# A change to a kernel

A Trainium2 kernel in raw Bass. Each change is traced through the code before it is run; then its result is given, and at the end why.

## The inputs

From the reference program:

~~~python
kernel_name = 'mk_adaln_attn_ffn_d1_seqx_r8_91f478'
~~~

The reference program's inputs, by name, type and shape:

~~~text
x: float32 [128, 32, 512]
cond_128: float32 [128, 128]
fside_S_0: float32 [32]
L0_cond_weight: float32 [32, 8, 9]
L0_cond_c_weight: float32 [32, 128]
L0_attn_q_codes: int32 [512, 4096]
L0_attn_q_scales: float32 [4, 4096]
L0_attn_k_codes: int32 [512, 1024]
L0_attn_k_scales: float32 [4, 1024]
L0_attn_v_codes: int32 [512, 1024]
L0_attn_v_scales: float32 [4, 1024]
L0_attn_o_codes: int32 [4096, 512]
L0_attn_o_scales: float32 [32, 512]
L0_cond2_W0: float32 [128, 128]
L0_cond2_b0: float32 [128]
L0_cond2_W1: float32 [128, 128]
L0_cond2_b1: float32 [128]
L0_cond2_W2: float32 [128, 8]
L0_cond2_b2: float32 [8]
L0_cond2_weight: float32 [8, 32, 32, 1]
L0_cond2_bias_k: float32 [8, 32]
L0_ffn_base_W: float32 [512, 512]
L0_ffn_gate_W: float32 [28, 512]
L0_ffn_lora_A: float32 [28, 8, 512]
L0_ffn_lora_B: float32 [28, 512, 8]
~~~

## The kernel

This version passes the check below. Parts that the changes do not touch are left out, as marked.

~~~python
from contextlib import ExitStack
import concourse.bass as bass
from concourse import mybir
F32 = mybir.dt.float32
F16 = mybir.dt.float16
BF16 = mybir.dt.bfloat16
I32 = mybir.dt.int32
U32 = mybir.dt.uint32
ALU = mybir.AluOpType
ACT = mybir.ActivationFunctionType
AX = mybir.AxisListType
P = 128
B, S, D = 128, 32, 512
TOKENS = B * S
TILES = TOKENS // P
TB = P // S
KT = D // P
CHUNK = 512
CHUNKS = TOKENS // CHUNK
# ... lines 20 to 26 stand in the diff
LT = LB + TAPS - 1
XTILES = 8
WKV, WQ, WO = 2 * KT * HD, KT * RF * HD, RF * D
WCODES = WKV + WQ + WO
PIECE = 1024
PIECES = WCODES // PIECE
FSCALE = 64.0
TINY = 1e-12
SM_SCALE = float(HD) ** -0.5
EXPERTS, RANK, LORA = 28, 8, 2.0
ER = EXPERTS * RANK
EH = ER // 2
GL = EXPERTS + ER
COND_K = 8
PASSES = ((0, 0), (0, 1), (1, 0))
class Rows:
    def __init__(self, nc):
        def dram(name, shape, dt=F16):
            return nc.dram_tensor(name, shape, dt, kind="Internal").ap()
        self.aggb = dram("aggb_rows", [B, S], F32)
        self.aggw = dram("aggw_rows", [B, 2, S * S])
# ... lines 48 to 54 stand in the diff
        banks = ctx.enter_context(nc.psum_tensor("banks", [P, 8, 512], F32))
        bank = [banks[:, n] for n in range(8)]
        accT = ctx.enter_context(nc.sbuf_tensor("accT", [P, NT, TOKENS], F32))
        hT = ctx.enter_context(nc.sbuf_tensor("hT", [P, CHUNKS, KT, 2, CHUNK], F16))
# ... lines 59 to 62 left out
class HeadWeights:
    def __init__(self, nc, c):
        def sb(name, shape, dt=F32):
            return c.enter_context(nc.sbuf_tensor(name, shape, dt))
        def sem(name):
            return c.enter_context(nc.semaphore(name))
        self.kv = sb("w_kv", [P, 2, WKV], F16)
# ... lines 70 to 76 stand in the diff
        self.rope_k = sb("rope_k", [P, 2, 2, S])
        self.cos2 = sb("cos2", [P, S])
        self.sin2 = sb("sin2", [P, S])
        self.mask_b = sb("mask_b", [P, CT * RF, S], BF16)
        self.ident = sb("ident", [P, P])
# ... lines 82 to 96 stand in the diff
        self.wait_piece(pool, g, 0)
        pool.tensor_scalar(self.kv[:, g % 2], self.codes[:, 0], -8.0, 1.0, ALU.add, ALU.mult).then_inc(self.piece_done, 1)
    def make_qo(self, pool, g, j):
        self.wait_piece(pool, g, j)
        dst = self.q[:, g % 2, (j - 1) * PIECE:j * PIECE] if j < 3 else self.o[:, g % 2, (j - 3) * PIECE:(j - 2) * PIECE]
        return pool.tensor_scalar(dst, self.codes[:, j % 2], -8.0, 1.0, ALU.add, ALU.mult).then_inc(self.piece_done, 1)
    def make_rope(self, pool, g):
        last_q = self.scales[:, g, 0:RF, KT - 1:KT].broadcast_to([P, RF, S])
        last_k = self.scales[:, g, K_ROW, KT - 1:KT].broadcast_to([P, S])
        for which, t in enumerate((self.cos2, self.sin2)):
            pool.tensor_tensor(self.rope_q[:, g % 2, which], t[:].unsqueeze(1).broadcast_to([P, RF, S]), last_q, ALU.mult)
            ins = pool.tensor_tensor(self.rope_k[:, g % 2, which], t[:], last_k, ALU.mult)
        return ins
def prepare_and_convolve(nc, c, a, bank, accT, hT, w, rows):
    def sb(name, shape, dt=F32):
        return c.enter_context(nc.sbuf_tensor(name, shape, dt))
    def sem(name):
        return c.enter_context(nc.semaphore(name))
    def sems(name, n):
        return [sem(f"{name}{m}") for m in range(n)]
    UNITS = KT * CGROUPS
    BLOCKS = P // LB
    HALF = P // 2
    xT = accT[:].rearrange("p n t -> p (n t)").rearrange("p (k g j b) -> p k g j b", k=KT, g=CGROUPS, j=BLOCKS)
    band = sb("band", [P, CGROUPS, CG, LT])
    h_f = sb("h_f", [P, 2, CG, P])
# ... lines 123 to 132 stand in the diff
    att = sb("att", [P, COND_K])
    att_T = sb("att_T", [COND_K, B])
    stat = sb("stat", [P, 4])
    agg_sb = sb("agg_sb", [P, S * S + S])
# ... lines 137 to 146 stand in the diff
    params_loaded = sem("params_loaded")
    kern_loaded = sem("kern_loaded")
    ident_loaded = sem("ident_loaded")
    band_loaded = sem("band_loaded")
    x_loaded = [sems(f"x_loaded{k}", CGROUPS) for k in range(KT)]
# ... lines 152 to 167 left out
    f_loaded = sems("f_loaded", 2)
    f_hi = sem("f_hi")
# ... lines 170 to 179 stand in the diff
    hT_hi = sem("hT_hi")
    hT_ready = sem("hT_ready")
# ... lines 182 to 195 left out
    def _(sp):
# ... lines 197 to 209 left out
        for dst, src in ((w.scales, a["scales"]), (w.cos2, a["cos2"]), (w.sin2, a["sin2"]), (mask_f, a["mask"])):
# ... lines 211 to 219 left out
        def store_f(m):
            _, dst, parts, cols = f_pieces[m]
# ... lines 222 to 233 left out
            load_f(j)
        for m in range(PIECES - 2, len(f_pieces)):
# ... lines 236 to 245 stand in the diff
    def _(pe):
        def conv(n):
# ... lines 248 to 258 left out
            for j in range(4):
                lo, hi = max(LB * j - PAD, 0), min(LB * j - PAD + LT, HALF)
                m0 = lo - (LB * j - PAD)
                pe.matmul(out[:, :, lo:hi], xT[:, k, g, j0 + j], band[:, g, :, m0:m0 + hi - lo], start=j == 0, stop=False,
                          skip_group_check=True)
# ... lines 264 to 273 left out
        def turn(t):
            u, half = t // 2, t % 2
            if t == 0:
                pe.wait_ge(ident_loaded, 16)
            pe.wait_ge(h_added, 2 * u + 2)
            if t >= 3:
                pe.wait_ge(hT_ready, t - 2)
            for s in range(4):
                mm = pe.transpose(bank[3 + t % 3][:, s * P:(s + 1) * P], h_f[:, u % 2, 4 * half + s], w.ident[:])
            mm.then_inc(hT_psum, 1)
# ... lines 284 to 301 left out
        for n in range(2 * UNITS):
# ... lines 303 to 308 left out
            if n in (4, 5):
# ... lines 310 to 312 left out
                m = n - 4
                pe.matmul(bank[7 - m], att_T[:], kern[:, 512 * m:512 * (m + 1)], start=True, stop=True).then_inc(agg_psum, 1)
# ... lines 315 to 323 stand in the diff
    def _(dve):
        def add_ctx(n):
# ... lines 326 to 350 left out
        def tables(m):
# ... lines 352 to 361 left out
            elif m == 4:
                dve.wait_ge(scale_step, 2)
                dve.tensor_tensor(w.scales[:], w.scales[:], w.ratios[:], ALU.add).then_inc(scale_step, 1)
            elif m < 5 + NKV // 2:
                dve.wait_ge(scale_step, 3)
                heads = slice(2 * (m - 5), 2 * (m - 4))
                dve.reciprocal(recips[:, heads], w.scales[:, heads]).then_inc(scale_step, 1)
# ... lines 369 to 390 stand in the diff
            dve.scalar_tensor_tensor(out=agg_hl[:, 1, cols], in0=agg_sb[:, cols], scalar=FSCALE, in1=agg_hl[:, 0, cols],
                                     op0=ALU.mult, op1=ALU.subtract).then_inc(agg_low, 1)
        def f_lows(m):
            _, _, parts, cols = f_pieces[m]
# ... lines 395 to 402 left out
        for n in range(2 * UNITS):
# ... lines 404 to 409 left out
            if n in (5, 6):
                m = n - 5
                dve.wait_ge(agg_psum, m + 1)
                dve.tensor_copy(agg_sb[:, 512 * m:512 * (m + 1)], bank[7 - m]).then_inc(agg_done, 1)
            if n == 7:
                dve.wait_ge(agg_psum, 3)
# ... lines 416 to 426 stand in the diff
                f_lows((n - 13) // 2)
        for t in range(2 * UNITS - 3, 2 * UNITS):
# ... lines 429 to 431 left out
        for n, (bias, src) in enumerate(((b0, bank[7]), (b1, bank[6]))):
# ... lines 433 to 456 left out
def attention_and_ffn(nc, c, a, banks, accT, hT, w, rows, out):
    def sb(name, shape, dt=F32):
        return c.enter_context(nc.sbuf_tensor(name, shape, dt))
    def sem(name):
        return c.enter_context(nc.semaphore(name))
    def sems(name, n):
        return [sem(f"{name}{m}") for m in range(n)]
    STEPS = NKV * CHUNKS
    FIRST = (0, 0, 0)
# ... lines 466 to 475 stand in the diff
    stats = sb("stats", [P, 3, CT * RF])
    o_hl = sb("o_hl", [P, 2, RF, CHUNK], F16)
    w_ready = sem("w_ready")
    mixw_zeroed = sem("mixw_zeroed")
    q_psum = sems("q_psum", RF)
# ... lines 481 to 483 left out
    v_psum = sem("v_psum")
    v_scaled = sem("v_scaled")
    scores_psum = sem("scores_psum")
    mask_written = sem("mask_written")
    pv_psum = sems("pv_psum", TB)
    o_psum = sems("o_psum", NT)
    o_scaled = sems("o_scaled", NT)
    k_moved = sem("k_moved")
    k_cos_done = sem("k_cos_done")
    k_sin_done = sem("k_sin_done")
# ... lines 494 to 504 stand in the diff
    exp_done = sem("exp_done")
    sum_done = sem("sum_done")
    inv_done = sem("inv_done")
    probs = sem("probs")
# ... lines 509 to 519 left out
    aggb = hT[:, 4:6].rearrange("p c k a t -> p (c k a t)").bitcast(F32)
    x_f = hT[:, 6:8].rearrange("p c k a t -> p (c k a t)").bitcast(F32).rearrange("p (t d) -> p t d", d=D)
    x_hl = w.q[:, 0].rearrange("p (n h d) -> p n h d", n=2, h=2)
# ... lines 523 to 536 stand in the diff
    mixw_loaded = sem("mixw_loaded")
    aggb_loaded = sem("aggb_loaded")
    iota_loaded = sem("iota_loaded")
    x_loaded = sems("xt_loaded", XTILES)
# ... lines 541 to 562 left out
    s_bank, kv_bank = banks[:, 6], banks[:, 7]
# ... lines 564 to 576 left out
    def at(step):
        return step[0] * CHUNKS + step[1]
# ... lines 579 to 585 left out
    def table(t, parts=slice(0, P)):
# ... lines 587 to 589 left out
    def _(sp):
        def wait_chunk(ch):
# ... lines 592 to 594 left out
            sp.wait_ge(v_psum, KT * (STEPS - CHUNKS + ch + 1))
        x_rows = a["x"].rearrange("(t p) l -> t p l", p=P)
        out_rows = out.rearrange("(t p) l -> t p l", p=P)
        def load_x(t):
            sp.dma_start(tile_of(t), x_rows[t]).then_inc(x_loaded[t % XTILES], 16)
# ... lines 600 to 620 stand in the diff
            g, ch, _ = i
            if g < NKV - 1:
                return
            if ch == 1:
                sp.dma_start(iota[:], a["iota"].partition_broadcast(P)).then_inc(iota_loaded, 16)
# ... lines 626 to 634 left out
            elif ch == 6:
                load_mixw(1)
                wait_chunk(5)
                sp.dma_start(aggb, rows.aggb.rearrange("b s -> (b s)").partition_broadcast(P)).then_inc(aggb_loaded, 16)
        def load_mixw(h):
# ... lines 640 to 662 stand in the diff
        for t in range(TILES - 1):
            store(t)
# ... lines 665 to 672 left out
    def _(pe):
        def project_q(n, tile, kt):
            if kt:
                pe.wait_ge(q_scaled[tile], 3 * at(n) + kt)
# ... lines 677 to 685 stand in the diff
                mm = pe.matmul(banks[:, tile], w.q[:, n[2], kt * RF * HD + tile * HD:kt * RF * HD + (tile + 1) * HD],
                               hT[:, n[1], kt, hp], start=kt == 0 and hp == 0, stop=hp == 1, skip_group_check=True)
            mm.then_inc(q_psum[tile], 1)
        def project_k(n, kt):
            if kt:
                pe.wait_ge(k_scaled, 3 * at(n) + kt)
            else:
                if n[1] == 0 and n[0]:
                    pe.wait_ge(w_ready, n[0])
                if at(n):
                    pe.wait_ge(v_moved, at(n))
            for hp in range(2):
                mm = pe.matmul(kv_bank, w.kv[:, n[2], kt * HD:(kt + 1) * HD], hT[:, n[1], kt, hp],
                               start=kt == 0 and hp == 0, stop=hp == 1, skip_group_check=True)
            mm.then_inc(k_psum, 1)
        def project_v(n, kt):
            if kt:
# ... lines 703 to 717 stand in the diff
            if at(i) == 0:
                pe.matmul(s_bank, w.ident_b[:], w.mask_b[:].rearrange("p n s -> p (n s)"), start=True, stop=False,
                          skip_group_check=True)
            for j in range(CT):
                for b in range(TB):
                    t = j * P + b * S
                    mm = pe.matmul(s_bank[b * S:(b + 1) * S, j * P:(j + 1) * P], k_f[:, 0, t:t + S], q_f[:, :, t:t + S],
                                   start=False, stop=j == CT - 1, skip_group_check=True)
            mm.then_inc(scores_psum, 1)
        def values(p, blocks):
            if blocks[0] == 0:
                if at(p):
# ... lines 730 to 739 stand in the diff
            for j in range(CT):
                for m, (vp, pp) in enumerate(PASSES):
                    for b in blocks:
                        block_rows = slice(b * S, (b + 1) * S)
                        mm = pe.matmul(pv_bank(p, b)[:, j * P:(j + 1) * P], v_hl[block_rows, p[1] % 2, vp, j],
                                       pT_hl[block_rows, pp, j * P:(j + 1) * P], start=j == 0 and m == 0, stop=m == 2, skip_group_check=True)
                        if j == CT - 1 and m == 2:
                            mm.then_inc(pv_psum[b], 1)
        def output(p, tile, h):
            if h:
# ... lines 750 to 756 stand in the diff
            for op in range(2):
                mm = pe.matmul(o_bank(tile), w.o[:, p[2], h * D + tile * P:h * D + (tile + 1) * P], o_hl[:, op, h],
                               start=h == 0 and op == 0, stop=op == 1, skip_group_check=True)
            mm.then_inc(o_psum[tile], 1)
        def transpose_acc(t):
# ... lines 762 to 768 left out
            for k in range(KT):
                mm = pe.transpose(xT_bank[:, k * P:(k + 1) * P], accT[:, k, t * P:(t + 1) * P], w.ident[:])
# ... lines 771 to 829 left out
        def lora_transpose(t):
# ... lines 831 to 835 left out
            for h in range(2):
                mm = pe.transpose(loraT_bank[:, h * P:(h + 1) * P], lora[:, t % 2, h * EH:(h + 1) * EH], w.ident[:])
            mm.then_inc(loraT_psum, 1)
        def lora_out(t):
# ... lines 840 to 842 left out
            for h in range(2):
                for i, (lp, wp) in enumerate(PASSES):
                    mm = pe.matmul(base_bank(t), loraT[:, t % 2, lp, h], lb[:, wp, h], start=False,
                                   stop=h == 1 and i == 2, skip_group_check=True)
            mm.then_inc(ffn_psum, 1)
# ... lines 848 to 923 stand in the diff
        project_k(FIRST, 0)
        project_q(FIRST, 1, 0)
        project_q(FIRST, 0, 1)
# ... lines 927 to 935 left out
        project_q(FIRST, 3, 2)
        project_q(FIRST, 1, 3)
        project_k(FIRST, 3)
# ... lines 939 to 953 stand in the diff
        scores(LAST)
        output(PRIOR, 0, 2)
# ... lines 956 to 1025 left out
    @block.vector
    def _(dve):
# ... lines 1028 to 1039 stand in the diff
        def turn_cos(n, pair):
# ... lines 1041 to 1064 stand in the diff
        def write_mask(i):
            if at(i):
# ... lines 1067 to 1078 left out
        def softmax_T(i):
            dve.wait_ge(probs, at(i) + 1)
            if at(i):
                dve.wait_ge(p_ready, at(i))
            dve.transpose(pT[:], sc[:]).then_inc(probs_T, 1)
        def out_low(p, b):
            dve.wait_ge(out_hi[b], at(p) + 1)
            hi, lo = (o_hl[:, part].rearrange("p h (j b q) -> p b j h q", b=TB, q=S)[:, b] for part in range(2))
            dve.tensor_tensor(lo, pv_bank(p, b).rearrange("p (j h q) -> p j h q", h=RF, q=S), hi, ALU.subtract).then_inc(out_ready[b], 1)
# ... lines 1088 to 1148 left out
        def finish(t):
# ... lines 1150 to 1152 left out
            dve.scalar_tensor_tensor(out=res[:, t % 2], in0=base_bank(t), scalar=1 / FSCALE, in1=tile_of(t),
                                     op0=ALU.mult, op1=ALU.add).then_inc(res_done, 1)
        def body(n, i, p, r):
# ... lines 1156 to 1214 stand in the diff
        scores_T(LAST)
        softmax_max(LAST)
# ... lines 1217 to 1265 left out
        for c in range(2):
# ... lines 1267 to 1269 left out
            dve.scalar_tensor_tensor(out=res[:, t % 2, half(c)], in0=end_bank(c), scalar=1 / FSCALE, in1=tile_of(t)[:, half(c)],
                                     op0=ALU.mult, op1=ALU.add).then_inc(res_done, 1)
    @block.gpsimd
    def _(pool):
        def rotate_k_sin(n):
# ... lines 1275 to 1282 stand in the diff
            ins.then_inc(k_sin_done, 1)
        def rotate_k_cos(n):
            pool.wait_ge(k_sin_done, at(n) + 1)
            pool.tensor_tensor(by_s(k_f[:, 0]), by_s(k_f[:, 0]), table(w.rope_k[:, n[2], 0]), ALU.mult).then_inc(k_cos_done, 1)
        def add_k(n):
# ... lines 1288 to 1299 stand in the diff
                               ALU.subtract).then_inc(shifted, 1)
        def normalize(i):
            pool.wait_ge(inv_done, at(i) + 1)
            pool.tensor_tensor(by_s(sc[:]), by_s(sc[:]), stats[:, 2].unsqueeze(2).broadcast_to([P, CT * RF, S]),
# ... lines 1304 to 1322 stand in the diff
        def dequantize(i):
            g, ch, _ = i
            if g == NKV - 1:
                if ch in (3, 4):
                    for tile in range(RF):
                        pool.wait_ge(q_psum[tile], KT * at(i))
                    pool.wait_ge(k_psum, KT * at(i))
                    pool.wait_ge(v_psum, KT * at(i))
                    pool.memset(part[ch - 1].bitcast(F32), 0.0).then_inc(mixw_zeroed, 1)
                return
            if ch == 0:
                if g:
                    pool.wait_ge(v_psum, KT * CHUNKS * g)
                w.make_kv(pool, g + 1)
            elif 2 <= ch < 6:
                if ch == 2 and g:
                    for tile in range(RF):
                        pool.wait_ge(q_psum[tile], KT * CHUNKS * g)
                if ch == 4 and g:
                    for tile in range(NT):
                        pool.wait_ge(o_psum[tile], RF * CHUNKS * g)
                w.make_qo(pool, g + 1, ch - 1)
            elif ch == 6:
                w.make_rope(pool, g + 1).then_inc(w_ready, 1)
        def x_low(t):
            pool.wait_ge(xs_hi, t + 1)
            pool.tensor_tensor(x_hl[:, t % 2, 1], tile_of(t), x_hl[:, t % 2, 0], ALU.subtract).then_inc(xs_ready, 1)
        def y_low(t):
            pool.wait_ge(y_hi, t + 1)
            pool.tensor_tensor(y_hl[:, t % 2, 1], y_f[:, t % 2], y_hl[:, t % 2, 0], ALU.subtract).then_inc(y_ready, 1)
# ... lines 1353 to 1383 stand in the diff
        p_high(LAST)
# ... lines 1385 to 1392 left out
    def _(act):
# ... lines 1394 to 1399 stand in the diff
                act.wait_ge(scores_psum, at(n))
            act.activation(k_f[:, 0], kv_bank, ACT.Copy).then_inc(k_moved, 1)
        def scale_o(p, tile, h):
            act.wait_ge(o_psum[tile], RF * at(p) + h + 1)
            act.activation(o_bank(tile), o_bank(tile), ACT.Copy, scale=w.ratios[:, p[0], RF + tile, h:h + 1]).then_inc(o_scaled[tile], 1)
        def out_high(p, b):
            act.wait_ge(pv_psum[b], at(p) + 1)
            hi = o_hl[:, 0].rearrange("p h (j b q) -> p b j h q", b=TB, q=S)[:, b]
            act.activation(hi, pv_bank(p, b).rearrange("p (j h q) -> p j h q", h=RF, q=S), ACT.Copy).then_inc(out_hi[b], 1)
# ... lines 1409 to 1414 stand in the diff
        def y_high(t):
            act.wait_ge(y_added, t + 1)
            act.activation(y_hl[:, t % 2, 0], y_f[:, t % 2], ACT.Copy).then_inc(y_hi, 1)
# ... lines 1418 to 1420 left out
        def lora_high(t):
            act.wait_ge(loraT_psum, t + 1)
            act.activation(loraT[:, t % 2, 0], loraT_bank.rearrange("p (h t) -> p h t", h=2), ACT.Copy).then_inc(loraT_hi, 1)
# ... lines 1424 to 1466 stand in the diff
                scale_q(n, 2, 2)
            if p:
                scale_o(p, 2, 2)
# ... lines 1470 to 1475 stand in the diff
        scale_q(FIRST, 0, 1)
        scale_q(FIRST, 2, 0)
        scale_q(FIRST, 1, 1)
        scale_q(FIRST, 0, 2)
        scale_q(FIRST, 3, 1)
        scale_q(FIRST, 1, 2)
        scale_q(FIRST, 2, 1)
        scale_q(FIRST, 3, 2)
# ... lines 1484 to 1496 stand in the diff
        scale_o(PRIOR, 1, 2)
        x_high(1)
        exp(LAST)
# ... lines 1500 to 1545 left out
def kernel(**inputs):
# ... lines 1547 to 1550 left out
    def cols(codes, perm=None):
        n = codes.shape[1] // NKV
        return codes.reshape(KT, P, NKV, n).transpose(2, 1, 0, 3).reshape(NKV, P, KT * n)
    def split_dims(m, heads):
        return m.reshape(m.shape[0], heads, HD // 2, 2).transpose(0, 1, 3, 2).reshape(m.shape[0], -1)
    codes = np.concatenate([
        cols(split_dims(i["L0_attn_k_codes"], NKV)), cols(i["L0_attn_v_codes"]),
        cols(split_dims(i["L0_attn_q_codes"], 32)),
        i["L0_attn_o_codes"].reshape(NKV, RF, P, D).transpose(0, 2, 1, 3).reshape(NKV, P, RF * D)], axis=2)
# ... lines 1560 to 1566 stand in the diff
    band = np.zeros((CG, LB, CGROUPS, CG, LT), np.float32)
    taps = i["L0_cond_weight"].reshape(CGROUPS, CG, CG, TAPS).transpose(2, 0, 1, 3)
    for at in range(LB):
        band[:, at, :, :, at:at + TAPS] = taps[..., ::-1]
    t, s = np.arange(S)[:, None], np.arange(S)[None, :]
    arrays = {
        "x": i["x"].reshape(TOKENS, D),
        "xT": i["x"].reshape(B, CGROUPS, CG, KT, P // LB, LB).transpose(2, 5, 3, 1, 4, 0).reshape(P, KT, CGROUPS, P // LB, B),
        "band": band.reshape(P, CGROUPS, CG, LT),
        "params": np.concatenate([
# ... lines 1577 to 1584 stand in the diff
        "scales": scales,
        "base_T": i["L0_ffn_base_W"].T.reshape(KT, P, D).transpose(1, 0, 2),
# ... lines 1587 to 1593 left out
        "mask": np.tile(np.where(t > s, np.float32(-1e30), np.float32(0)), (TB, 1)),
# ... lines 1595 to 1603 left out
~~~

## The check

Each version is built for the chip and then run in the instruction-level simulator with its race detector on. The run must end, and the outputs must be finite and agree with the reference within bounds. A version can fail by a data race, a semaphore race, a deadlock, NaN or inf, wrong values, a read of memory that it has not written, or a refusal by the build. The simulator fills memory that was never written with NaN and refuses most reads of bytes that still belong to an earlier tile.

## Change 1, to the kernel above

~~~diff
--- before.py
+++ after.py
@@ -20,7 +20,7 @@
 CT = CHUNK // P
 NKV, RF, HD = 8, 4, 128
 NT = D // P
-ROWS, K_ROW = RF + NT + 1, RF + NT
+ROWS, K_ROW, V_ROW = RF + NT + 2, RF + NT, RF + NT + 1
 TAPS, PAD, CGROUPS = 9, 4, 4
 CG = S // CGROUPS
 LB = P // CG
@@ -48,7 +48,6 @@
         self.base = dram("base_rows", [P, 2, KT, D])
         self.gl = dram("gl_rows", [P, 2, KT, GL])
         self.lb = dram("lb_rows", [EH, 2, 2, D])
-        self.vt = dram("vt_rows", [NKV, KT * HD], F32)
 def layer(nc, a, out):
     rows = Rows(nc)
     with ExitStack() as ctx:
@@ -70,7 +69,6 @@
         self.q = sb("w_q", [P, 2, WQ], F16)
         self.o = sb("w_o", [P, 2, WO], F16)
         self.codes = sb("codes", [P, 2, PIECE], I32)
-        self.v_table = sb("v_table", [P, 2, KT, HD])
         self.scales = sb("scales", [P, NKV, ROWS, KT])
         self.ratios = sb("ratios", [P, NKV, ROWS, KT])
         self.rope_q = sb("rope_q", [P, 2, 2, RF, S])
@@ -82,15 +80,12 @@
         self.ident_b = sb("ident_b", [P, P], BF16)
         self.codes_loaded = [sem(f"codes_loaded{n}") for n in range(2)]
         self.piece_done = sem("piece_done")
-        self.v_table_loaded = sem("v_table_loaded")
     def load_piece(self, sp, a, g, j):
         if j >= 2:
             sp.wait_ge(self.piece_done, PIECES * g + j - 1)
         elif g:
             sp.wait_ge(self.piece_done, PIECES * g - j)
         sp.dma_start(self.codes[:, j % 2], a["codes"][g, :, j * PIECE:(j + 1) * PIECE]).then_inc(self.codes_loaded[j % 2], 16)
-    def load_v_table(self, sp, rows, g):
-        sp.dma_start(self.v_table[:, g % 2].rearrange("p k d -> p (k d)"), rows.vt[g].partition_broadcast(P)).then_inc(self.v_table_loaded, 16)
     def wait_piece(self, pool, g, j):
         pool.wait_ge(self.codes_loaded[j % 2], 16 * ((PIECES + 1 - j % 2) // 2 * g + j // 2 + 1))
     def make_kv(self, pool, g):
@@ -123,10 +118,10 @@
     params = sb("params", [P, a["params"].shape[1]])
     at = 0
     parts = []
-    for cols in (B, P, 1, S, S, P, 1, COND_K, COND_K, NKV * KT):
+    for cols in (B, P, 1, S, S, P, 1, COND_K, COND_K):
         parts.append(params[:, at:at + cols])
         at += cols
-    cond_T, w0, b0, cw_T, fside, w1, b1, w2, b2, v_scales = parts
+    cond_T, w0, b0, cw_T, fside, w1, b1, w2, b2 = parts
     kern = sb("kern", [COND_K, S * S + S])
     ctx_sb = sb("ctx_sb", [P, S])
     hid = sb("hid", [P, 2, B])
@@ -137,10 +132,6 @@
     mask_f = sb("mask_f", [P, S])
     recips = sb("recips", [P, NKV, ROWS, KT])
     agg_hl = sb("agg_hl", [P, 2, S * S], F16)
-    v_inv = sb("v_inv", [P, NKV, KT])
-    v_ratios = sb("v_ratios", [P, NKV, KT])
-    v_mask = sb("v_mask", [P, NKV, KT])
-    v_rows = sb("v_rows", [NKV * KT, HD])
     f_src = sb("f_src", [P, 2, 512])
     f_hl = sb("f_hl", [P, 2, 2, 512], F16)
     zeroed = sem("zeroed")
@@ -170,10 +161,6 @@
     f_low = sem("f_low")
     f_stored = sems("f_stored", 2)
     scale_step = sem("scale_step")
-    v_step = sem("v_step")
-    v_rows_psum = sem("v_rows_psum")
-    v_rows_done = sem("v_rows_done")
-    v_rows_stored = sem("v_rows_stored")
     conv_psum = sem("conv_psum")
     h_added = sem("h_added")
     hT_psum = sem("hT_psum")
@@ -236,10 +223,7 @@
             store_f(m)
             if m + 2 < len(f_pieces):
                 load_f(m + 2)
-        sp.wait_ge(v_rows_done, 1)
-        sp.dma_start(rows.vt.rearrange("g (k d) -> (g k) d", d=HD), v_rows[:]).then_inc(v_rows_stored, 16)
         sp.wait_ge(agg_stored, 32)
-        sp.wait_ge(v_rows_stored, 16)
         for m in range(2):
             sp.wait_ge(f_stored[m], 16 * len(f_pieces) // 2)
     @block.tensor
@@ -315,9 +299,6 @@
             if n == 6:
                 pe.wait_ge(agg_done, 1)
                 pe.matmul(bank[7][:, 0:S], att_T[:], kern[:, S * S:], start=True, stop=True).then_inc(agg_psum, 1)
-            if n == 18:
-                pe.wait_ge(v_step, 6)
-                pe.transpose(bank[6][0:NKV * KT, 0:HD], v_ratios[:].rearrange("p g k -> p (g k)"), w.ident[:]).then_inc(v_rows_psum, 1)
         turn(2 * UNITS - 2)
         turn(2 * UNITS - 1)
     @block.vector
@@ -369,22 +350,6 @@
             else:
                 dve.wait_ge(scale_step, 3 + NKV // 2)
                 dve.tensor_tensor(w.ratios[:, :, :, 0:KT - 1], w.scales[:, :, :, 0:KT - 1], recips[:, :, :, 1:KT], ALU.mult)
-        def v_table(m):
-            vs = v_scales.rearrange("p (g k) -> p g k", k=KT)
-            if m:
-                dve.wait_ge(v_step, m)
-            if m == 0:
-                dve.tensor_tensor(v_inv[:], vs, vs, ALU.mult).then_inc(v_step, 1)
-            elif m == 1:
-                dve.tensor_scalar(v_mask[:], v_inv[:], TINY * TINY, 2 * TINY, ALU.is_lt, ALU.mult).then_inc(v_step, 1)
-            elif m == 2:
-                dve.tensor_tensor(vs, vs, v_mask[:], ALU.add).then_inc(v_step, 1)
-            elif m == 3:
-                dve.reciprocal(v_inv[:], vs).then_inc(v_step, 1)
-            elif m == 4:
-                dve.tensor_tensor(v_ratios[:, :, 0:KT - 1], vs[:, :, 0:KT - 1], v_inv[:, :, 1:KT], ALU.mult).then_inc(v_step, 1)
-            else:
-                dve.tensor_copy(v_ratios[:, :, KT - 1], vs[:, :, KT - 1]).then_inc(v_step, 1)
         def agg_lows(m):
             dve.wait_ge(agg_hi, 1)
             cols = slice(512 * m, 512 * (m + 1))
@@ -416,11 +381,6 @@
                 dve.tensor_copy(agg_sb[:, S * S:], bank[7][:, 0:S]).then_inc(agg_done, 1)
             if n in (10, 11):
                 agg_lows(n - 10)
-            if 8 <= n < 14:
-                v_table(n - 8)
-            if n == 19:
-                dve.wait_ge(v_rows_psum, 1)
-                dve.tensor_copy(v_rows[:], bank[6][0:NKV * KT, 0:HD]).then_inc(v_rows_done, 1)
             if n >= 12 and n % 2 == 0:
                 tables(n // 2 - 6)
             if 13 <= n < 13 + 2 * len(f_pieces) and n % 2:
@@ -466,10 +426,10 @@
     BEFORE, PRIOR, LAST = ((NKV - 1, ch, (NKV - 1) % 2) for ch in range(CHUNKS - 3, CHUNKS))
     q_f = sb("q_f", [P, RF, CHUNK])
     q_sin = sb("q_sin", [P, 2, CHUNK])
-    q_sw = sb("q_sw", [P, 2, CHUNK])
     k_f = sb("k_f", [P, 2, CHUNK])
     v_hl = sb("v_hl", [P, 2, 2, CT, HD], F16)
-    v_f = sb("v_f", [P, CT, HD])
+    v_f = sb("v_f", [P, CHUNK])
+    vT_hl = sb("vT_hl", [P, 2, CHUNK], F16)
     sc = sb("sc", [P, CHUNK])
     pT = sb("pT", [P, CHUNK])
     pT_hl = sb("pT_hl", [P, 2, CHUNK], F16)
@@ -494,11 +454,11 @@
     k_ready = sem("k_ready")
     q_cos_done = sems("q_cos_done", 2)
     q_sin_done = sems("q_sin_done", 2)
-    q_swapped = sems("q_swapped", 2)
     q_ready = sems("q_ready", 2)
     v_hi = sem("v_hi")
     v_moved = sem("v_moved")
     v_ready = sem("v_ready")
+    v_turned = sem("v_turned")
     sc_read = sem("sc_read")
     max_done = sem("max_done")
     shifted = sem("shifted")
@@ -523,14 +483,14 @@
     y_hl = w.o[:, 0].rearrange("p (n h d) -> p n h d", n=2, h=2)
     y_f = w.codes[:, 0].bitcast(F32).rearrange("p (n d) -> p n d", n=2)
     res = w.codes[:, 1].bitcast(F32).rearrange("p (n d) -> p n d", n=2)
-    lora = q_sw[:, 0, 0:2 * ER].rearrange("p (n e) -> p n e", n=2)
+    lora = q_sin[:, 0, 0:2 * ER].rearrange("p (n e) -> p n e", n=2)
     loraT = w.kv[0:EH, 0].rearrange("p (n l h t) -> p n l h t", n=2, l=2, h=2)
     iota = sb("iota", [P, EXPERTS])
     logits = sb("logits", [P, 2, EXPERTS])
     top = sb("top", [P, 2, 8])
     top_at = sb("top_at", [P, 2, 8], U32)
     topv = sb("topv", [P, 2, 8])
-    gates = q_sw[:, 1, 0:4 * EXPERTS].rearrange("p (n m e) -> p n m e", n=2, m=2)
+    gates = sb("gates", [P, 2, 2, EXPERTS])
     base_loaded = sem("base_loaded")
     gl_loaded = sem("gl_loaded")
     lb_loaded = sem("lb_loaded")
@@ -600,21 +560,16 @@
         def store(t):
             sp.wait_ge(res_done, t + 1)
             sp.dma_start(out_rows[t], res[:, t % 2]).then_inc(out_stored[t % 2], 16)
-        def swap(n, pair):
-            sp.wait_ge(q_sin_done[pair], at(n) + 1)
-            if pair or at(n):
-                sp.wait_ge(q_ready[1 - pair], at(n) + pair)
-            for h in range(2):
-                sp.dma_start(q_sw[64 * h:64 * (h + 1)], q_sin[64 * (1 - h):64 * (2 - h)]).then_inc(q_swapped[pair], 16)
+        def turn_v(n):
+            sp.wait_ge(v_ready, at(n) + 1)
+            if at(n) >= 2:
+                sp.wait_ge(pv_psum[TB - 1], at(n) - 1)
+            sp.dma_start(v_hl[:, n[1] % 2].rearrange("p v j d -> p (v j) d"), vT_hl[:].rearrange("p v t -> p (v t)"),
+                         transpose=True).then_inc(v_turned, 16)
         def load_weights(i):
             g, ch, _ = i
-            if g + 1 < NKV:
-                if ch in (1, 3, 4):
-                    w.load_piece(sp, a, g + 1, {1: 2, 3: 3, 4: 4}[ch])
-                if ch == 2:
-                    if g:
-                        sp.wait_ge(v_moved, CHUNKS * g)
-                    w.load_v_table(sp, rows, g + 1)
+            if g + 1 < NKV and ch in (1, 3, 4):
+                w.load_piece(sp, a, g + 1, {1: 2, 3: 3, 4: 4}[ch])
             if g + 2 < NKV and ch in (5, 6):
                 w.load_piece(sp, a, g + 2, 6 - ch)
         def load_ffn(i):
@@ -640,23 +595,19 @@
             for b in range(TB):
                 sp.dma_start(mixw[b * S:(b + 1) * S, h, :, b * S:(b + 1) * S],
                              rows.aggw[:, h].rearrange("(t b) (i o) -> b i t o", b=TB, i=S)[b]).then_inc(mixw_loaded, 16)
-        w.load_v_table(sp, rows, 0)
         for j in range(2):
             w.load_piece(sp, a, 1, j)
         def body(n, i, p, r):
             if i:
-                swap(i, 1)
+                turn_v(i)
             if i:
                 load_weights(i)
                 load_ffn(i)
-            if n:
-                swap(n, 0)
-        swap(FIRST, 0)
         program(body)
-        swap(LAST, 1)
         wait_chunk(6)
         for t in range(XTILES // 2):
             load_x(t)
+        turn_v(LAST)
         wait_chunk(7)
         for t in range(XTILES // 2, XTILES):
             load_x(t)
@@ -677,9 +628,9 @@
             else:
                 if n[1] == 0 and n[0]:
                     pe.wait_ge(w_ready, n[0])
-                if at(n) and tile in (0, 2):
+                if at(n) and tile in (0, 3):
+                    pe.wait_ge(q_sin_done[tile // 2], at(n))
                     pe.wait_ge(q_cos_done[tile // 2], at(n))
-                    pe.wait_ge(q_sin_done[tile // 2], at(n))
                 if tile == 1 and at(n) >= 2:
                     pe.wait_ge(out_ready[3], at(n) - 1)
             for hp in range(2):
@@ -703,15 +654,13 @@
                 pe.wait_ge(v_scaled, 3 * at(n) + kt)
             else:
                 pe.wait_ge(k_moved, at(n) + 1)
-            for j in range(CT):
-                for hp in range(2):
-                    mm = pe.matmul(kv_bank[:, j * HD:(j + 1) * HD], hT[:, n[1], kt, hp, j * P:(j + 1) * P],
-                                   w.kv[:, n[2], (KT + kt) * HD:(KT + kt + 1) * HD], start=kt == 0 and j == 0 and hp == 0,
-                                   stop=hp == 1, skip_group_check=True)
+            for hp in range(2):
+                mm = pe.matmul(kv_bank, w.kv[:, n[2], (KT + kt) * HD:(KT + kt + 1) * HD], hT[:, n[1], kt, hp],
+                               start=kt == 0 and hp == 0, stop=hp == 1, skip_group_check=True)
             mm.then_inc(v_psum, 1)
         def scores(i):
+            pe.wait_ge(k_ready, at(i) + 1)
             pe.wait_ge(q_ready[1], at(i) + 1)
-            pe.wait_ge(k_ready, at(i) + 1)
             pe.wait_ge(q_ready[0], at(i) + 1)
             if at(i):
                 pe.wait_ge(mask_written, at(i))
@@ -730,10 +679,10 @@
                     pe.wait_ge(acc_added[3], at(p))
                     pe.wait_ge(acc_added[2], at(p))
                 pe.wait_ge(p_ready, at(p) + 1)
-                pe.wait_ge(v_ready, at(p) + 1)
+                pe.wait_ge(v_turned, 16 * (at(p) + 1))
                 if p != LAST:
+                    pe.wait_ge(q_sin_done[0], at(p) + 2)
                     pe.wait_ge(q_cos_done[0], at(p) + 2)
-                    pe.wait_ge(q_sin_done[0], at(p) + 2)
             else:
                 for b in range(2):
                     pe.wait_ge(out_ready[b], at(p) + 1)
@@ -750,7 +699,7 @@
                 pe.wait_ge(o_scaled[tile], 3 * at(p) + h)
             else:
                 if tile == 0:
-                    for b in (1, 2, 0, 3):
+                    for b in (0, 1, 2, 3):
                         pe.wait_ge(out_ready[b], at(p) + 1)
                 if tile >= 2:
                     pe.wait_ge(acc_added[tile - 2], at(p) + 1)
@@ -848,76 +797,72 @@
         def body(n, i, p, r):
             if n:
                 project_q(n, 0, 0)
+            if i:
+                project_v(i, 0)
             if p:
                 values(p, range(TB))
             if n:
                 project_q(n, 0, 1)
             if i:
+                project_v(i, 1)
+            if n:
+                project_q(n, 3, 0)
+                project_q(n, 0, 2)
+            if i:
                 project_v(i, 2)
             if n:
+                project_q(n, 1, 0)
                 project_q(n, 2, 0)
-                project_q(n, 3, 0)
-                project_q(n, 1, 0)
-                project_q(n, 0, 2)
             if i:
                 project_v(i, 3)
-            if n:
-                project_q(n, 2, 1)
-                project_q(n, 1, 1)
             if p:
                 output(p, 0, 0)
                 output(p, 1, 0)
             if n:
+                project_q(n, 1, 1)
                 project_k(n, 0)
             if p:
                 output(p, 0, 1)
+                output(p, 1, 1)
+            if i:
+                scores(i)
+            if p:
+                output(p, 0, 2)
+                output(p, 1, 2)
+            if n:
+                project_k(n, 1)
+                project_q(n, 1, 2)
+            if p:
+                output(p, 0, 3)
+                output(p, 1, 3)
             if n:
                 project_q(n, 3, 1)
-            if p:
-                output(p, 1, 1)
-            if n:
-                project_k(n, 1)
-            if p:
-                output(p, 0, 2)
-            if i:
-                scores(i)
-            if p:
-                output(p, 1, 2)
-                output(p, 0, 3)
-            if n:
+                project_q(n, 1, 3)
+            if p:
+                output(p, 2, 0)
+                output(p, 3, 0)
+            if n:
+                project_q(n, 0, 3)
                 project_k(n, 2)
-                project_q(n, 1, 2)
-            if p:
-                output(p, 1, 3)
-            if n:
-                project_q(n, 0, 3)
-            if p:
-                output(p, 2, 0)
+                project_q(n, 2, 1)
+            if p:
+                output(p, 2, 1)
+                output(p, 3, 1)
+            if n:
+                project_q(n, 3, 2)
+                project_q(n, 2, 2)
+            if p:
+                output(p, 2, 2)
             if n:
                 project_k(n, 3)
-                project_q(n, 1, 3)
-            if p:
-                output(p, 3, 0)
-                output(p, 2, 1)
-            if n:
-                project_v(n, 0)
-            if p:
-                output(p, 3, 1)
-            if n:
-                project_q(n, 2, 2)
-            if p:
-                output(p, 2, 2)
-            if n:
-                project_v(n, 1)
             if p:
                 output(p, 3, 2)
             if n:
-                project_q(n, 3, 2)
+                project_q(n, 2, 3)
             if p:
                 output(p, 2, 3)
                 output(p, 3, 3)
             if n:
-                project_q(n, 2, 3)
                 project_q(n, 3, 3)
         project_q(FIRST, 0, 0)
         project_q(FIRST, 3, 0)
@@ -939,15 +884,15 @@
         project_q(FIRST, 2, 2)
         project_q(FIRST, 3, 3)
         project_q(FIRST, 2, 3)
-        project_v(FIRST, 0)
-        project_v(FIRST, 1)
         program(body)
+        project_v(LAST, 0)
         values(PRIOR, range(TB))
-        project_v(LAST, 2)
+        project_v(LAST, 1)
         output(PRIOR, 0, 0)
         output(PRIOR, 1, 0)
+        project_v(LAST, 2)
+        output(PRIOR, 0, 1)
         project_v(LAST, 3)
-        output(PRIOR, 0, 1)
         transpose_acc(0)
         output(PRIOR, 1, 1)
         transpose_acc(1)
@@ -1028,12 +973,16 @@
         def scale_k(n, kt):
             dve.wait_ge(k_psum, KT * at(n) + kt + 1)
             dve.tensor_scalar(kv_bank, kv_bank, w.ratios[:, n[0], K_ROW, kt:kt + 1], None, ALU.mult).then_inc(k_scaled, 1)
-        def turn(n, pair, which, dst):
-            t = w.rope_q[:, n[2], which, 2 * pair:2 * pair + 2].unsqueeze(2).broadcast_to([P, 2, CHUNK // S, S])
-            q = banks[:, 2 * pair:2 * pair + 2].rearrange("p t (b s) -> p t b s", s=S)
+        def scale_v(n, kt):
+            dve.wait_ge(v_psum, KT * at(n) + kt + 1)
+            dve.tensor_scalar(kv_bank, kv_bank, w.ratios[:, n[0], V_ROW, kt:kt + 1], None, ALU.mult).then_inc(v_scaled, 1)
+        def turn(n, pair, which, src, dst):
+            n_parts = src.stop - src.start
+            t = w.rope_q[src, n[2], which, 2 * pair:2 * pair + 2].unsqueeze(2).broadcast_to([n_parts, 2, CHUNK // S, S])
+            q = banks[src, 2 * pair:2 * pair + 2].rearrange("p t (b s) -> p t b s", s=S)
             return dve.tensor_tensor(dst.rearrange("p t (b s) -> p t b s", s=S), q, t, ALU.mult)
         def wait_q(n, pair):
-            for tile in ((1, 0), (3, 2))[pair]:
+            for tile in ((0, 1), (3, 2))[pair]:
                 dve.wait_ge(q_psum[tile], KT * at(n) + KT)
             if n[1] == 0 and n[0]:
                 dve.wait_ge(w_ready, n[0])
@@ -1041,24 +990,14 @@
             wait_q(n, pair)
             if at(n):
                 dve.wait_ge(scores_psum, at(n))
-            turn(n, pair, 0, q_f[:, 2 * pair:2 * pair + 2]).then_inc(q_cos_done[pair], 1)
+            turn(n, pair, 0, slice(0, P), q_f[:, 2 * pair:2 * pair + 2]).then_inc(q_cos_done[pair], 1)
         def turn_sin(n, pair):
+            if pair or at(n):
+                dve.wait_ge(q_ready[1 - pair], at(n) + pair)
             wait_q(n, pair)
-            if pair or at(n):
-                dve.wait_ge(q_swapped[1 - pair], 32 * (at(n) + pair))
-            turn(n, pair, 1, q_sin[:]).then_inc(q_sin_done[pair], 1)
-        def scale_v(n, kt):
-            dve.wait_ge(v_psum, KT * at(n) + kt + 1)
-            if n[1] == 0 and kt == 0:
-                dve.wait_ge(w.v_table_loaded, 16 * (n[0] + 1))
-            v = kv_bank.rearrange("p (j d) -> p j d", d=HD)
-            table = w.v_table[:, n[2], kt].unsqueeze(1).broadcast_to([P, CT, HD])
-            if kt < KT - 1:
-                dve.tensor_tensor(v, v, table, ALU.mult).then_inc(v_scaled, 1)
-            else:
-                if at(n):
-                    dve.wait_ge(v_ready, at(n))
-                dve.tensor_tensor(v_f[:], v, table, ALU.mult).then_inc(v_moved, 1)
+            for h in range(2):
+                ins = turn(n, pair, 1, slice(64 * (1 - h), 64 * (2 - h)), q_sin[64 * h:64 * (h + 1)])
+            ins.then_inc(q_sin_done[pair], 1)
         def scores_T(i):
             dve.wait_ge(scores_psum, at(i) + 1)
             dve.transpose(sc[:], s_bank).then_inc(sc_read, 1)
@@ -1156,59 +1095,50 @@
             if i:
                 turn_cos(i, 1)
                 turn_sin(i, 1)
+                scale_v(i, 1)
             if p:
                 out_low(p, 3)
-            if i:
-                scale_v(i, 2)
-            if p:
-                out_low(p, 0)
                 out_low(p, 2)
                 out_low(p, 1)
-            if i:
-                scale_v(i, KT - 1)
+                out_low(p, 0)
+            if n:
+                scale_k(n, 0)
+            if i:
                 write_mask(i)
             if n:
-                scale_k(n, 0)
                 scale_k(n, 1)
             if i:
                 scores_T(i)
                 softmax_max(i)
             if p:
                 add_out(p, 0)
-            if n:
-                scale_k(n, 2)
-            if p:
                 add_out(p, 1)
             if i:
                 softmax_sum(i)
                 softmax_inverse(i)
             if n:
+                scale_k(n, 2)
+                turn_cos(n, 0)
+            if i:
+                softmax_T(i)
+            if n:
                 turn_sin(n, 0)
-                scale_v(n, 0)
-                turn_cos(n, 0)
-            if i:
-                softmax_T(i)
-            if n:
-                scale_v(n, 1)
             if p:
                 add_out(p, 2)
                 add_out(p, 3)
         scale_k(FIRST, 0)
         scale_k(FIRST, 1)
         scale_k(FIRST, 2)
+        turn_cos(FIRST, 0)
         turn_sin(FIRST, 0)
-        scale_v(FIRST, 0)
-        turn_cos(FIRST, 0)
-        scale_v(FIRST, 1)
         program(body)
         turn_cos(LAST, 1)
         turn_sin(LAST, 1)
+        scale_v(LAST, 1)
         out_low(PRIOR, 3)
-        scale_v(LAST, 2)
-        out_low(PRIOR, 0)
         out_low(PRIOR, 2)
         out_low(PRIOR, 1)
-        scale_v(LAST, KT - 1)
+        out_low(PRIOR, 0)
         write_mask(LAST)
         add_x(0)
         add_x(1)
@@ -1275,8 +1205,7 @@
             pool.wait_ge(k_moved, at(n) + 1)
             if at(n):
                 pool.wait_ge(k_ready, at(n))
-            if at(n) >= 1:
-                pool.wait_ge(probs, at(n) + 0)
+            pool.wait_ge(q_ready[0], at(n) + 1)
             for h in range(2):
                 src = slice(64 * (1 - h), 64 * (2 - h))
                 ins = pool.tensor_tensor(by_s(k_f[64 * h:64 * (h + 1), 1]), by_s(k_f[src, 0]), table(w.rope_k[:, n[2], 1], src), ALU.mult)
@@ -1288,12 +1217,9 @@
             pool.wait_ge(k_cos_done, at(n) + 1)
             pool.tensor_tensor(k_f[:, 0], k_f[:, 0], k_f[:, 1], ALU.add).then_inc(k_ready, 1)
         def add_q(n, pair):
-            pool.wait_ge(q_swapped[pair], 32 * (at(n) + 1))
-            pool.wait_ge(q_cos_done[pair], at(n) + 1)
-            if at(n) == 0 and pair == 0:
-                pool.wait_ge(k_sin_done, 1)
+            pool.wait_ge(q_sin_done[pair], at(n) + 1)
             q = q_f[:, 2 * pair:2 * pair + 2]
-            pool.tensor_tensor(q, q, q_sw[:], ALU.add).then_inc(q_ready[pair], 1)
+            pool.tensor_tensor(q, q, q_sin[:], ALU.add).then_inc(q_ready[pair], 1)
         def shift(i):
             pool.wait_ge(max_done, at(i) + 1)
             pool.tensor_tensor(by_s(sc[:]), by_s(sc[:]), stats[:, 0].unsqueeze(2).broadcast_to([P, CT * RF, S]),
@@ -1304,19 +1230,17 @@
                                ALU.mult).then_inc(probs, 1)
         def p_high(i):
             pool.wait_ge(probs_T, at(i) + 1)
-            if i != LAST:
-                pool.wait_ge(k_sin_done, at(i) + 2)
             if at(i):
                 pool.wait_ge(pv_psum[TB - 1], at(i))
             pool.tensor_copy(pT_hl[:, 0], pT[:]).then_inc(p_hi, 1)
         def v_high(n):
             pool.wait_ge(v_moved, at(n) + 1)
-            if at(n) >= 2:
-                pool.wait_ge(pv_psum[TB - 1], at(n) - 1)
-            pool.tensor_copy(v_hl[:, n[1] % 2, 0], v_f[:]).then_inc(v_hi, 1)
+            if at(n):
+                pool.wait_ge(v_turned, 16 * at(n))
+            pool.tensor_copy(vT_hl[:, 0], v_f[:]).then_inc(v_hi, 1)
         def v_low(n):
             pool.wait_ge(v_hi, at(n) + 1)
-            pool.tensor_tensor(v_hl[:, n[1] % 2, 1], v_f[:], v_hl[:, n[1] % 2, 0], ALU.subtract).then_inc(v_ready, 1)
+            pool.tensor_tensor(vT_hl[:, 1], v_f[:], vT_hl[:, 0], ALU.subtract).then_inc(v_ready, 1)
         def p_low(i):
             pool.wait_ge(p_hi, at(i) + 1)
             pool.tensor_tensor(pT_hl[:, 1], pT[:], pT_hl[:, 0], ALU.subtract).then_inc(p_ready, 1)
@@ -1353,31 +1277,29 @@
         def body(n, i, p, r):
             if i:
                 rotate_k_cos(i)
+                add_q(i, 1)
                 add_k(i)
-                add_q(i, 1)
+                dequantize(i)
+                shift(i)
                 v_high(i)
                 v_low(i)
-                dequantize(i)
-                shift(i)
                 normalize(i)
-            if n:
-                rotate_k_sin(n)
-            if i:
                 p_high(i)
                 p_low(i)
             if n:
                 add_q(n, 0)
+                rotate_k_sin(n)
+        add_q(FIRST, 0)
         rotate_k_sin(FIRST)
-        add_q(FIRST, 0)
         program(body)
         rotate_k_cos(LAST)
+        add_q(LAST, 1)
         add_k(LAST)
-        add_q(LAST, 1)
+        v_high(LAST)
+        v_low(LAST)
         x_low(0)
         x_low(1)
         shift(LAST)
-        v_high(LAST)
-        v_low(LAST)
         y_low(0)
         normalize(LAST)
         x_low(2)
@@ -1394,6 +1316,9 @@
         def scale_q(n, tile, kt):
             act.wait_ge(q_psum[tile], KT * at(n) + kt + 1)
             act.activation(banks[:, tile], banks[:, tile], ACT.Copy, scale=w.ratios[:, n[0], tile, kt:kt + 1]).then_inc(q_scaled[tile], 1)
+        def scale_v(n, kt):
+            act.wait_ge(v_psum, KT * at(n) + kt + 1)
+            act.activation(kv_bank, kv_bank, ACT.Copy, scale=w.ratios[:, n[0], V_ROW, kt:kt + 1]).then_inc(v_scaled, 1)
         def move_k(n):
             act.wait_ge(k_psum, KT * at(n) + KT)
             if at(n):
@@ -1409,6 +1334,11 @@
         def exp(i):
             act.wait_ge(shifted, at(i) + 1)
             act.activation(sc[:], sc[:], ACT.Exp, scale=SM_SCALE).then_inc(exp_done, 1)
+        def move_v(n):
+            act.wait_ge(v_psum, KT * at(n) + KT)
+            if at(n):
+                act.wait_ge(v_ready, at(n))
+            act.activation(v_f[:], kv_bank, ACT.Copy, scale=w.scales[:, n[0], V_ROW, KT - 1:KT]).then_inc(v_moved, 1)
         def x_high(t):
             act.wait_ge(x_ready, t + 1)
             act.activation(x_hl[:, t % 2, 0], tile_of(t), ACT.Copy).then_inc(xs_hi, 1)
@@ -1424,43 +1354,48 @@
         def body(n, i, p, r):
             if n:
                 scale_q(n, 0, 0)
-            if p:
+            if i:
+                scale_v(i, 0)
+            if p:
+                out_high(p, 1)
+                out_high(p, 2)
                 out_high(p, 3)
-                out_high(p, 2)
                 out_high(p, 0)
             if n:
                 scale_q(n, 0, 1)
-            if p:
-                out_high(p, 1)
-            if n:
-                scale_q(n, 2, 0)
+                scale_q(n, 3, 0)
+                scale_q(n, 0, 2)
+            if i:
+                scale_v(i, 2)
+            if n:
                 scale_q(n, 1, 0)
-                scale_q(n, 3, 0)
-                scale_q(n, 2, 1)
+            if i:
+                move_v(i)
             if p:
                 scale_o(p, 0, 0)
                 scale_o(p, 1, 0)
+            if n:
+                scale_q(n, 1, 1)
+            if p:
                 scale_o(p, 0, 1)
                 scale_o(p, 1, 1)
             if n:
-                scale_q(n, 0, 2)
+                scale_q(n, 2, 0)
             if p:
                 scale_o(p, 0, 2)
-            if n:
-                scale_q(n, 1, 1)
-            if p:
                 scale_o(p, 1, 2)
             if n:
+                scale_q(n, 1, 2)
+            if i:
+                exp(i)
+            if n:
                 scale_q(n, 3, 1)
-                scale_q(n, 1, 2)
-            if i:
-                exp(i)
             if p:
                 scale_o(p, 2, 0)
-            if n:
-                move_k(n)
-            if p:
                 scale_o(p, 3, 0)
+            if n:
+                scale_q(n, 2, 1)
+            if p:
                 scale_o(p, 2, 1)
                 scale_o(p, 3, 1)
             if n:
@@ -1470,6 +1405,7 @@
                 scale_o(p, 3, 2)
             if n:
                 scale_q(n, 3, 2)
+                move_k(n)
         scale_q(FIRST, 0, 0)
         scale_q(FIRST, 3, 0)
         scale_q(FIRST, 1, 0)
@@ -1484,13 +1420,16 @@
         move_k(FIRST)
         scale_q(FIRST, 2, 2)
         program(body)
+        scale_v(LAST, 0)
+        out_high(PRIOR, 1)
+        out_high(PRIOR, 2)
         out_high(PRIOR, 3)
-        out_high(PRIOR, 2)
         out_high(PRIOR, 0)
-        out_high(PRIOR, 1)
         scale_o(PRIOR, 0, 0)
         scale_o(PRIOR, 1, 0)
+        scale_v(LAST, 2)
         scale_o(PRIOR, 0, 1)
+        move_v(LAST)
         scale_o(PRIOR, 1, 1)
         x_high(0)
         scale_o(PRIOR, 0, 2)
@@ -1560,7 +1499,8 @@
     scales = np.concatenate([
         split_dims(i["L0_attn_q_scales"], 32).reshape(KT, NKV, RF, P).transpose(3, 1, 2, 0),
         i["L0_attn_o_scales"].reshape(NKV, RF, NT, P).transpose(3, 0, 2, 1),
-        split_dims(i["L0_attn_k_scales"], NKV).reshape(KT, NKV, 1, P).transpose(3, 1, 2, 0)], axis=2)
+        split_dims(i["L0_attn_k_scales"], NKV).reshape(KT, NKV, 1, P).transpose(3, 1, 2, 0),
+        i["L0_attn_v_scales"].reshape(KT, NKV, 1, P).transpose(3, 1, 2, 0)], axis=2)
     inv_freq = (1.0 / np.float32(10000.0) ** (np.arange(0, HD, 2, dtype=np.float32) / np.float32(HD))).astype(np.float32)
     f = np.arange(S, dtype=np.float32)[None, :] * inv_freq[:, None]
     cos, sin = np.cos(f), np.sin(f)
@@ -1577,8 +1517,7 @@
             i["cond_128"].T, i["L0_cond2_W0"], i["L0_cond2_b0"].reshape(P, 1), i["L0_cond_c_weight"].T,
             np.broadcast_to(i["fside_S_0"].reshape(1, S), (P, S)), i["L0_cond2_W1"],
             i["L0_cond2_b1"].reshape(P, 1), i["L0_cond2_W2"],
-            np.broadcast_to(i["L0_cond2_b2"].reshape(1, COND_K), (P, COND_K)),
-            i["L0_attn_v_scales"].reshape(KT, NKV, HD).transpose(2, 1, 0).reshape(HD, NKV * KT)], axis=1),
+            np.broadcast_to(i["L0_cond2_b2"].reshape(1, COND_K), (P, COND_K))], axis=1),
         "kern": np.concatenate([i["L0_cond2_weight"].reshape(COND_K, S, S).transpose(0, 2, 1).reshape(COND_K, S * S),
                                 i["L0_cond2_bias_k"].reshape(COND_K, S)], axis=1),
         "codes": codes,
~~~

### Trace

**1. The hunks, in order.**
- Constants: `ROWS` goes 9 to 10, with new `V_ROW` = 9.
- `Rows`, `HeadWeights`, prepare phase: `vt`, `v_table` and `v_step`/`v_rows_*` go, with the transpose through `bank[6]`. `params` loses 32 columns.
- Buffers: `q_sw` goes. `v_f` becomes `[P, CHUNK]`. `vT_hl` `[P, 2, CHUNK]` F16 and `v_turned` are new. `lora` moves to `q_sin`, and `gates` gets its own tensor.
- SP: `swap` goes and `turn_v` (a transposing DMA `vT_hl` -> `v_hl`) comes.
- PE: `project_v` yields V transposed in `kv_bank`. Waits of `project_q`, `scores`, `values` and `output` change, and the body is reordered.
- DVE: `scale_v` becomes a per-partition scale, `turn` takes `src`, and the order changes.
- Pool: waits of `rotate_k_sin`, `add_q`, `p_high` and `v_high` change, and the order changes.
- ACT: `scale_v` and `move_v` are new, and the order changes.
- Host: V scales move from `params` to `scales`.

**2. Scale tables.** Host rows: RF 4 + NT 4 + K 1 + V 1 = 10 = `ROWS`, and V lands at 9. V codes and V scales both skip `split_dims`, so they agree. `w.ratios[..., 0:KT-1]` covers all rows and heads, as does the TINY fix. `move_v` applies `w.scales[:, g, V_ROW, KT-1]`, the factor that `v_ratios[:, :, KT-1]` held before. The params widths lose one entry on both sides, and `NKV * KT` = 32 matches the dropped array. Closed.

**3. V product.** `pe.matmul(kv_bank, w.kv[.. (KT + kt) * HD ..], hT[:, n[1], kt, hp], ...)` has stationary 128 x 128 and moving 128 x 512, so the output is [d, token] in one bank. A scale depending on d is then per partition, which suits `V_ROW`. `start` is set only at kt=0, hp=0. Scaling in place by ACT or DVE keeps the written bits, as the Trainium skill's PSUM page says (only TensorE changes them), so kt=1 adds to scaled data.

**4. `v_scaled` with two incrementing engines: can a wait be met by the wrong one?** Step 0: ACT makes 1, PE waits 1 and issues kt=1, DVE waits `v_psum` 2 and makes 2. PE waits 2, ACT waits `v_psum` 3 and makes 3. Each increment needs the previous one through PE. Step 20 gives 61, 62, 63 alike, and step 63 gives 190, 191, 192. Closed.

**5. `kv_bank` turnover.** `project_v(i, 0)` waits `k_moved >= at(i) + 1`. `project_k(n, 0)` waits `v_moved >= at(n)`, which `move_v(i)` gives. The four `project_v(i, ..)` precede `project_k(n, 0)` in the body. No collision.

**6. `v_f` and `vT_hl`.** `move_v(n)` waits `v_ready >= at(n)`, so Pool's last read is done. `v_high(n)` waits `v_turned >= 16 * at(n)`, so the previous DMA has landed before `vT_hl` is rewritten. `turn_v(n)` waits `v_ready >= at(n) + 1`, after both halves. Two DMAs on `v_turned` never overlap, since DMA n needs `v_ready` n+1 behind that wait. The partial-count hazard of a shared DMA semaphore is absent.

**7. `v_hl` slots.** Slot `n[1] % 2` equals the parity of `at(n)` (CHUNKS = 8). At step 2, `turn_v` waits `pv_psum[3] >= 1`, meaning `values` of step 0. At step 20 it waits 19 (step 18), and at 63 it waits 62 (step 61). Block 3's last matmul is the final one of `values`, and the TensorE page has matmuls complete in program order. `values(p)` waits `v_turned >= 16 * (at(p) + 1)`. Closed.

**8. Is the transpose legal and mapped correctly?** The DMA page asks for HWDGE, an SBUF destination, 2 bytes, partitions in multiples of 16 and 32-byte alignment. Here it is SP, F16 and 128 partitions, and the phase's preceding printed tensors are multiples of 32 bytes. Input column v*512 + j*128 + p goes to `out[p, (v j), d]`, so `v_hl[p, v, j, d]` is token j*128+p of half v, which `values` reads. All transposes are on SP, so the two-stream corruption does not arise. How the builder folds a three-dimensional output is not stated by the Trainium skill; this mapping is the natural one.

**9. Q rotation.** Half h of `q_sin` gets `q[1-h] * table[1-h]`, the result of the old multiply and swap. `src` starts at 64 or 0 for both inputs. One input is PSUM and one SBUF, and the output is 64 partitions wide. `q_sin` serves both pairs: pair 1 waits `q_ready[0] >= at(n)+1` and pair 0 waits `q_ready[1] >= at(n)`. Closed.

**10. `add_q` loses its `q_cos_done` wait.** Does `q_sin_done` cover cos? In prologue, body and epilogue `turn_cos` precedes `turn_sin` for the same n and pair. The Trainium skill calls the VectorE queue strict FIFO. The semaphore of the later, independent op comes after the earlier write here. `make_rope` already signals several outputs by its last instruction, though on Pool. Small residual risk only.

**11. Q banks.** Tiles 0 and 3 now wait for both reads. PE issues 0 before 1 and 3 before 2 in each body (`project_q(n, 3, 0)` precedes `project_q(n, 2, 0)`), so each pair's first writer carries the wait. `values(p)` waits `q_sin_done[0] >= at(p)+2`. `pv_bank` stands in omitted lines. The tile 1 wait on `out_ready[3]` is kept before `project_q(n, 1, 0)`, and all `out_low` still precede `write_mask(i)`.

**12. Deadlock on a middle body, n=20, i=19, p=18.**
- DVE starts with pair 1 of i: its q came last body, and `q_ready[0]` 20 too. Then `scale_v(i, 1)` needs PE's second V matmul group, behind `values(p)`, which needs `v_turned` 304 and `p_ready` from the last body.
- ACT `out_high` follows `values`. `scale_v(i, 2)` follows `scale_q(n, 0, 2)`, and PE has the same order.
- `project_k(n, 0)` -> `scale_k(n, 0)` -> `write_mask(i)` -> `scores(i)` -> `project_k(n, 1)` -> `scale_k(n, 1)` -> `scores_T(i)`. It is acyclic.
- `output(p, 2, 0)` needs `acc_added[0]`, after `softmax_max(i)`, whose inputs are ready. `exp(i)` needs `shift(i)`, behind `dequantize(i)`.
- `project_k(n, 3)` needs `scale_k(n, 2)`, after `softmax_inverse(i)`, after `exp(i)`. `normalize(i)` needs `v_low(i)`, needing `turn_v(i-1)`, which SP issued earlier.
- `softmax_T` -> `turn_sin(n, 0)` -> `add_q(n, 0)` -> `rotate_k_sin(n)`, whose `q_ready[0]` wait is on an earlier Pool op.

No cycle.

**13. SP behind `turn_v`.** It now precedes `load_weights(i)`. `dequantize` at ch 3, 4 and 5 uses pieces 2, 3 and 4, loaded at ch 1, 3 and 4, always an earlier body. Pool never needs this body's load to reach `v_low(i)`. Closed.

**14. First and last steps.** FIRST: `add_q` then `rotate_k_sin`; `turn_sin(FIRST, 0)` skips its wait at step 0. LAST: `scale_v` 0, 1, 2 are on ACT, DVE, ACT; `v_low(LAST)` precedes `x_low(0)` on Pool; `turn_v(LAST)` needs only `move_v(LAST)` and `pv_psum` 62. Nothing loops back to `load_x(4..7)`.

**15. Reuse and space.** `lora` takes 448 of 512 columns of `q_sin[:, 0]`. Its last attention reader is `add_q(LAST, 1)`, the same reader `q_sw` had, now before `x_low(0)`. In the attention phase space falls (8192 bytes out, 2048 + 448 + 256 in).

**16. Weighing.** No fault found. The riskiest access is the transposing DMA into `v_hl`, closed by `sp.wait_ge(pv_psum[TB - 1], at(n) - 1)` on one side and `pe.wait_ge(v_turned, 16 * (at(p) + 1))` on the other. Residual doubt sits in the builder's view of that DMA and in the omitted `pv_bank` and epilogue lines. The forecast is that it passes.

Verdict before the run: it passes the check (chance of passing: 83 in 100).

### Result

The version passed the check.

## Why change 1 passed

A near version deadlocked:

~~~text
DeadlockException: Deadlock detected!
simulate(): machine quiescent with 76 timeline(s) still parked — deadlock:
  core 0 I-1231: parked on SemWait { wait: SyncWait { sync_type: semaphore, id: 192, ant_name: Some("v_ready"), wait_mode: sem_ge_imm, wait_value: Some(64), wait_reg: None }, receive_overhead_ns: 0 }
  core 0 I-13973: parked on SemWait { wait: SyncWait { sync_type: semaphore, id: 193, ant_name: Some("v_turned"), wait_mode: sem_ge_imm, wait_value: Some(1024), wait_reg: None }, receive_overhead_ns: 29 }
~~~

From that version to this one:

~~~diff
--- before.py
+++ after.py
@@ -1296,4 +1296,6 @@
         add_q(LAST, 1)
         add_k(LAST)
+        v_high(LAST)
+        v_low(LAST)
         x_low(0)
         x_low(1)
~~~

The easiest place to break is the epilogue. `program(body)` calls `v_high(i)` and `v_low(i)` only for steps 0 to 62, so step 63 needs its own calls. This version has `v_high(LAST)` and `v_low(LAST)` after `add_k(LAST)`, and they supply the 64th `v_ready`.

SP's `turn_v(LAST)` waits `v_ready >= 63 + 1 = 64`. The near version lacks both calls, so `v_ready` stops at 63. Its message shows I-1231 parked on `v_ready` 64, likely that wait, and I-13973 parked on `v_turned` 1024. The latter is 16 * 64, the wait of `values(LAST)`, which only the unissued transpose could meet.

With the calls present the chain is acyclic: `move_v(LAST)` gives `v_moved` 64, `v_turned` 1008 comes from step 62, then `v_high`, `v_low`, `turn_v(LAST)`, `values(LAST)`. Both calls stand before `x_low(0)`, and `turn_v(LAST)` stands before the SP loads of the upper half of the x tiles. The rule is from the code: each count waited for needs its own increment. The message confirms it. No chip run is shown.

The trace in hindsight. The forecast was right. Steps 6, 7 and 12 decided it, with step 14 for the tail. Step 14 is false in "`turn_v(LAST)` needs only `move_v(LAST)` and `pv_psum` 62": it waits `v_ready` 64, made by `v_low(LAST)` behind `v_high(LAST)`, which also waits `v_turned` 16 * 63 = 1008. The step did place `v_low(LAST)` before `x_low(0)`, but never tied it to that count. The other numbers recount correctly.

The result settles, for the simulator, the folding of the transpose output in step 8 and the dropped `q_cos_done` wait in step 10. Step 8's mapping was partly a guess, and steps 11 and 12 leaned on left-out `pv_bank` and mask lines.

To carry over. When a per-step product gains a new consumer with counted waits, check that the code after the loop issues the producer for the last step, and work out the final wait value (here `v_ready` 64 and `v_turned` 1024) against the number of increments.
